# A change to a kernel

A Trainium2 kernel in Tile for eight cores. Each change is traced through the code before it is run; then its result is given, and at the end why.

## The inputs

From the reference program:

~~~python
kernel_name = 'mk_xattn_ffn_d2_seqx_r4_ba8db4'
~~~

The reference program's inputs, by name, type and shape, before any split over the cores:

~~~text
x: bfloat16 [4, 512, 512]
ctx_2048: bfloat16 [4, 512, 512]
mask_Bx1xS2_ff0: bfloat16 [4, 1, 512]
L0_ffn_Wsh_up: bfloat16 [2, 512, 256]
L0_ffn_Wsh_down: bfloat16 [2, 256, 512]
L0_ffn_Wrt_up: bfloat16 [16, 512, 256]
L0_ffn_Wrt_down: bfloat16 [16, 256, 512]
L0_ffn_W_router: bfloat16 [512, 16]
L1_xattn_Wq: bfloat16 [512, 2048]
L1_xattn_Wk: bfloat16 [512, 2048]
L1_xattn_Wv: bfloat16 [512, 2048]
L1_xattn_Wo: bfloat16 [2048, 512]
L1_ffn_W1: bfloat16 [2048, 512]
L1_ffn_W2: bfloat16 [512, 2048]
L1_ffn_W3: bfloat16 [2048, 512]
~~~

## The kernel

This version passes the check below.

~~~python
import functools
import numpy as np
import ml_dtypes
from concourse import bass, mybir
from concourse.libnrt import (
    TRN2_NUM_CORES_PER_NODE,
    PhysicalAddress,
    get_dma_mask_from_physical,
    logical_to_physical_core_id,
)
from concourse.kernels.custom_comms.operand import DstId, remote_transfer
F32 = mybir.dt.float32
I32 = mybir.dt.int32
BF = mybir.dt.bfloat16
AX = mybir.AxisListType
AL = mybir.AluOpType
AF = mybir.ActivationFunctionType
GROUPS = [list(range(8))]
NODE = TRN2_NUM_CORES_PER_NODE
PAIR_SPEC = ("core_a", "core_b")
ALL_SPEC = ("core_a", "core_b", "hbm")
def input_shard_spec():
    return {
        "x": (PAIR_SPEC, "hbm", None),
        "ctx_2048": (PAIR_SPEC, None, None),
        "mask_Bx1xS2_ff0": (PAIR_SPEC, None, None),
        "L1_xattn_Wk": (None, "hbm"),
        "L1_xattn_Wv": (None, "hbm"),
        "L1_ffn_W1": (ALL_SPEC, None),
        "L1_ffn_W2": (ALL_SPEC, None),
        "L1_ffn_W3": (ALL_SPEC, None),
    }
def _hadamard(n):
    h = np.array([[1.0]], dtype=np.float32)
    while h.shape[0] < n:
        h = np.block([[h, h], [h, -h]])
    return h
@functools.cache
def _same_arms():
    return [logical_to_physical_core_id(g, 0, trn_type="TRN2") for g in range(NODE)] == [
        logical_to_physical_core_id(g, 1, trn_type="TRN2") for g in range(NODE)
    ]
def _arm_target(arm, rank):
    lg = arm.logical % NODE
    tgt = lg - lg % 8 + rank
    phys = logical_to_physical_core_id(tgt, arm.node_id_4 & 1, trn_type="TRN2")
    mask = get_dma_mask_from_physical(arm.pa.phys, phys)
    pa = PhysicalAddress.from_phys(phys)
    return DstId(rid=pa.rid, pnc=pa.pnc), [e for e in range(16) if mask >> e & 1]
def kernel(tc, ins, outs):
    nc = tc.nc
    out = outs[0]
    n_arms = NODE if _same_arms() else 4 * NODE
    ident_d = nc.inline_tensor(np.eye(128, dtype=np.float32).astype(ml_dtypes.bfloat16), name="ident_b")
    had_d = nc.inline_tensor(_hadamard(128).astype(ml_dtypes.bfloat16), name="had128")
    sel = np.zeros((16, 16, 128), np.float32)
    for e in range(16):
        sel[e, e, :] = 1.0
    sel_d = nc.inline_tensor(sel.astype(ml_dtypes.bfloat16), name="sel16")
    rt = np.ones((128, 336), np.float32)
    rt[:, 0:128] = np.triu(np.ones((128, 128)), 1)
    rt[:, 256:320] = np.arange(1, 65)
    rt[:, 320:336] = np.arange(16)
    rt_d = nc.inline_tensor(rt.astype(ml_dtypes.bfloat16), name="route")
    from contextlib import ExitStack
    with ExitStack() as st:
        C = st.enter_context(tc.sbuf_pool(name="const", bufs=1))
        wk2 = st.enter_context(tc.sbuf_pool(name="work", bufs=2))
        wk4 = st.enter_context(tc.sbuf_pool(name="work4", bufs=4))
        OV = st.enter_context(tc.sbuf_pool(name="ov", bufs=1))
        turns = {}
        def ov(name, shape, dtype, off):
            return OV.tile(shape, dtype, name=name, tag="%s_%d" % (name, off), offset=off)
        def rot(name, shape, dtype, off, n, size):
            k = turns.get(name, 0)
            turns[name] = k + 1
            return OV.tile(shape, dtype, name=name, tag="%s_%d" % (name, k), offset=off + (k % n) * size)
        KB = 1024
        pmm = st.enter_context(tc.psum_pool(name="pmm", bufs=4))
        ptr = st.enter_context(tc.psum_pool(name="ptr", bufs=2))
        pac = st.enter_context(tc.psum_pool(name="pac", bufs=2))
        ET = mybir.EngineType
        st.enter_context(tc.manual_schedule(engines={ET.PE, ET.Pool, ET.SP}))
        early = ExitStack()
        early.enter_context(tc.manual_schedule(engines={ET.PE, ET.Pool, ET.SP, ET.Activation, ET.DVE}))
        x_bf = ov("x_bf", [128, 2, 512], BF, 90 * KB)
        nc.sync.dma_start(out=x_bf[:], in_=ins["x"][0].rearrange("(t p) f -> p t f", p=128))
        identb = C.tile([128, 128], BF, name="identb")
        nc.scalar.dma_start(out=identb[:], in_=ident_d[:])
        ctx = ov("ctx", [128, 4, 512], BF, 48 * KB)
        ctx_src = ins["ctx_2048"][0].rearrange("(t p) f -> p t f", p=128)
        nc.sync.dma_start(out=ctx[:, 0:2], in_=ctx_src[:, 0:2])
        nc.sync.dma_start(out=ctx[:, 2:4], in_=ctx_src[:, 2:4])
        wk_src = ins["L1_xattn_Wk"][:].rearrange("(c p) f -> p c f", p=128)
        wv_src = ins["L1_xattn_Wv"][:].rearrange("(c p) f -> p c f", p=128)
        Wk = [C.tile([128, 4, 512], BF, name="Wk%d" % i, tag="wkv%d" % i) for i in range(2)]
        Wv = [C.tile([128, 4, 512], BF, name="Wv%d" % i, tag="wkv%d" % (2 + i)) for i in range(2)]
        nc.sync.dma_start(out=Wk[0][:, :, 0:256], in_=wk_src[:, :, 0:256])
        nc.sync.dma_start(out=Wk[0][:, :, 256:512], in_=wk_src[:, :, 256:512])
        nc.sync.dma_start(out=Wk[1][:], in_=wk_src[:, :, 512:1024])
        bias_b = ov("bias_b", [128, 512], BF, 114 * KB)
        nc.sync.dma_start(out=bias_b[:], in_=ins["mask_Bx1xS2_ff0"][0, 0].partition_broadcast(128))
        nc.sync.dma_start(out=Wv[0][:], in_=wv_src[:, :, 0:512])
        nc.sync.dma_start(out=Wv[1][:], in_=wv_src[:, :, 512:1024])
        pid = nc.sync.partition_id()
        hb = nc.sync.snap(pid % 2)
        warm = C.tile([128, 512], BF, name="warm")
        nc.vector.memset(warm[:], 0.0)
        nhalf = C.tile([128, 1], F32, name="nhalf")
        nc.gpsimd.memset(nhalf[:], -0.5)
        ones2 = C.tile([2, 128], F32, name="ones2")
        nc.gpsimd.memset(ones2[:], 1.0)
        amall = C.tile([2, 8, 1], F32, name="amall")
        Kown = C.tile([128, 8, 512], BF, name="Kown")
        Vown = C.tile([128, 4, 1024], BF, name="Vown")
        Kpeer = C.tile([128, 8, 512], BF, name="Kpeer")
        Vpeer = C.tile([128, 4, 1024], BF, name="Vpeer")
        ccA = tc.collective(replica_groups=GROUPS, shared_outs=[amall[:], Kpeer[:], Vpeer[:]], sems=2)
        cc = ccA.__enter__()
        def ln_a(xt):
            s6 = wk4.tile([128, 6], F32, name="s6")
            nc.vector.bn_stats(out=s6[:], in_=xt)
            mv = wk4.tile([128, 2], F32, name="mv")
            nc.vector.bn_aggr(out=mv[:], in_=s6[:])
            rs = wk4.tile([128, 1], F32, name="rs")
            ve = wk4.tile([128, 1], F32, name="ve")
            nc.vector.tensor_scalar(out=ve[:], in0=mv[:, 1:2], scalar1=1e-5, scalar2=None, op0=AL.add)
            nc.gpsimd.tensor_tensor(out=rs[:], in0=ve[:], in1=nhalf[:], op=AL.pow)
            return mv, rs
        def normed(xt, mr, dst):
            nc.vector.tensor_scalar(
                out=dst, in0=xt, scalar1=mr[0][:, 0:1], scalar2=mr[1][:], op0=AL.subtract, op1=AL.mult
            )
        def ln_pre(xt):
            mr = ln_a(xt)
            xn = wk2.tile([128, 512], BF, name="xn")
            normed(xt, mr, xn[:])
            return xn
        def transpose4(src, dst):
            pt = ptr.tile([128, 4, 128], BF, name="pt")
            for c in range(4):
                nc.tensor.transpose(pt[:, c, :], src[:, c * 128 : (c + 1) * 128], identb[:])
            nc.vector.tensor_copy(out=dst, in_=pt[:])
        def ln_post(xn, nm):
            xT = C.tile([128, 4, 128], BF, name="xT" + nm)
            transpose4(xn, xT[:])
            return xT
        pw_ = pac.tile([128, 512], F32, name="acc")
        for i in range(9):
            nc.tensor.matmul(pw_[:], lhsT=warm[:, 0:128], rhs=warm[:], start=True, stop=True)
        identf = C.tile([128, 128], F32, name="identf")
        nc.vector.tensor_copy(out=identf[:], in_=identb[:])
        y = ov("y", [128, 2, 512], F32, 60 * KB)
        am = C.tile([128, 2], F32, name="am")
        s6 = [wk4.tile([128, 6], F32, name="s6") for _ in range(2)]
        st_ = [
            (wk4.tile([128, 2], F32, name="mv"), wk4.tile([128, 1], F32, name="rs")) for _ in range(2)
        ]
        ve = [wk4.tile([128, 1], F32, name="ve") for _ in range(2)]
        for t in range(2):
            nc.vector.bn_stats(out=s6[t][:], in_=x_bf[:, t, :])
        for t in range(2):
            nc.vector.bn_aggr(out=st_[t][0][:], in_=s6[t][:])
        for t in range(2):
            nc.vector.tensor_scalar(out=ve[t][:], in0=st_[t][0][:, 1:2], scalar1=1e-5, scalar2=None, op0=AL.add)
            nc.gpsimd.tensor_tensor(out=st_[t][1][:], in0=ve[t][:], in1=nhalf[:], op=AL.pow)
        nc.vector.tensor_reduce(
            out=am[:, 1:2], in_=ctx[:], axis=AX.XY, op=AL.max, apply_absolute_value=True
        )
        for t in range(2):
            normed(x_bf[:, t, :], st_[t], y[:, t, :])
        nc.vector.tensor_reduce(out=am[:, 0:1], in_=y[:], axis=AX.XY, op=AL.max, apply_absolute_value=True)
        ctxT = ov("ctxT", [128, 4, 512], BF, 68 * KB)
        for k2 in range(2):
            for c2 in range(2):
                pt = (pmm if k2 else ptr).tile([128, 2, 2, 128], BF, name="mm" if k2 else "pt")
                for c in range(2):
                    for k in range(2):
                        cc_ = 2 * c2 + c
                        nc.tensor.transpose(
                            pt[:, c, k, :], ctx[:, 2 * k2 + k, cc_ * 128 : (cc_ + 1) * 128], identb[:]
                        )
                nc.scalar.copy(
                    ctxT[:, 2 * c2 : 2 * c2 + 2, k2 * 256 : (k2 + 1) * 256], pt[:].rearrange("p c k b -> p c (k b)")
                )
        kps = {}
        def k_head(h, c0=0, c1=4):
            if c0 == 0:
                kps[h] = pmm.tile([128, 512], F32, name="mm")
            p = kps[h]
            for c in range(c0, c1):
                nc.tensor.matmul(
                    p[:], lhsT=Wk[h // 4][:, c, (h % 4) * 128 : (h % 4 + 1) * 128], rhs=ctxT[:, c, :],
                    start=c == 0, stop=c == 3,
                )
            if c1 == 4:
                nc.scalar.copy(Kown[:, h, :], p[:])
        def v_part(i):
            hf, kt = i // 4, i % 4
            p = pmm.tile([128, 512], F32, name="mm")
            for c in range(4):
                nc.tensor.matmul(
                    p[:], lhsT=ctxT[:, c, kt * 128 : (kt + 1) * 128], rhs=Wv[hf][:, c, :],
                    start=c == 0, stop=c == 3,
                )
            nc.scalar.copy(Vown[:, kt, hf * 512 : (hf + 1) * 512], p[:])
        pk = [pmm.tile([128, 512], F32, name="mm") for _ in range(2)]
        for k2 in range(2):
            for h in range(2):
                for c in range(4):
                    nc.tensor.matmul(
                        pk[h][:, k2 * 256 : (k2 + 1) * 256], lhsT=Wk[0][:, c, h * 128 : (h + 1) * 128],
                        rhs=ctxT[:, c, k2 * 256 : (k2 + 1) * 256], start=c == 0, stop=c == 3,
                    )
        for h in range(2):
            nc.scalar.copy(Kown[:, h, :], pk[h][:])
        k_head(2)
        k_head(3, 0, 2)
        pam = pac.tile([2, 128], F32, name="acc")
        nc.tensor.matmul(pam[:], lhsT=am[:], rhs=identf[:], start=True, stop=True)
        amloc = C.tile([2, 1], F32, name="amloc")
        nc.vector.tensor_reduce(out=amloc[:], in_=pam[:], axis=AX.X, op=AL.max)
        inc = cc.remote_dma_broadcast_einops(
            amall[:], amloc[:], remote_sem=cc.sems[0], repeat="R p f -> S p R f"
        )
        gate = ov("gate", [2, 1024], BF, 0)
        nc.gpsimd.tensor_copy(out=gate[:, 0:1], in_=amloc[:])
        cc.wait_inc(cc.sems[0], inc, acquire=[amall[:]])
        xb = ov("xb", [128, 2, 512], F32, 64 * KB)
        for t in range(2):
            nc.gpsimd.tensor_tensor(out=xb[:, t, :], in0=x_bf[:, t, :], in1=bias_b[:], op=AL.add)
        k_head(3, 2, 4)
        gm = C.tile([2, 1], F32, name="gm")
        nc.vector.tensor_reduce(out=gm[:], in_=amall[:].rearrange("p a b -> p (a b)"), axis=AX.X, op=AL.max)
        gd = C.tile([2, 2], F32, name="gd")
        nc.vector.tensor_scalar(out=gd[:], in0=identf[0:2, 0:2], scalar1=gm[:, 0:1], scalar2=None, op0=AL.mult)
        k_head(4)
        pg = pac.tile([128, 2], F32, name="acc")
        nc.tensor.matmul(pg[:], lhsT=ones2[:], rhs=gd[:], start=True, stop=True)
        gb = C.tile([128, 2], F32, name="gb")
        nc.vector.tensor_scalar(out=gb[:], in0=pg[:], scalar1=1e-12, scalar2=None, op0=AL.max)
        rg = C.tile([128, 2], F32, name="rg")
        nc.vector.reciprocal(rg[:], gb[:])
        VK = float(2 ** 20 + 1)
        sv = C.tile([128, 2], F32, name="sv")
        nc.vector.tensor_scalar(out=sv[:], in0=rg[:], scalar1=448.0, scalar2=None, op0=AL.mult)
        inv = C.tile([128, 1], F32, name="inv")
        nc.vector.tensor_scalar(
            out=inv[:], in0=gb[:, 0:1], scalar1=gb[:, 1:2], scalar2=1.0 / (448.0 * 448.0), op0=AL.mult, op1=AL.mult
        )
        def load_up(name, src, off):
            u = ov(name, [128, 4, 256], BF, off * KB)
            nc.sync.dma_start(out=u[:], in_=src.rearrange("(c p) f -> p c f", p=128))
            return u
        def load_down(name, src, off):
            d = ov(name, [128, 2, 512], BF, off * KB)
            nc.sync.dma_start(out=d[:], in_=src.rearrange("(c p) f -> p c f", p=128))
            return d
        su, sd, ru, rd = [], [], [], []
        su.append(load_up("su0", ins["L0_ffn_Wsh_up"][0], 0))
        Wr = C.tile([128, 4, 16], BF, name="Wr")
        nc.sync.dma_start(out=Wr[:], in_=ins["L0_ffn_W_router"][:].rearrange("(c p) f -> p c f", p=128))
        cst = C.tile([128, 336], BF, name="cst")
        nc.sync.dma_start(out=cst[:], in_=rt_d[:])
        W2 = ov("W2", [64, 2048], BF, 56 * KB)
        nc.sync.dma_start(out=W2[:], in_=ins["L1_ffn_W2"][:])
        W13 = ov("W13", [128, 2, 2, 512], BF, 52 * KB)
        nc.sync.dma_start(out=W13[:, 0], in_=ins["L1_ffn_W1"][:].rearrange("(t p) f -> p t f", p=128))
        su.append(load_up("su1", ins["L0_ffn_Wsh_up"][1], 2))
        nc.sync.dma_start(out=W13[:, 1], in_=ins["L1_ffn_W3"][:].rearrange("(t p) f -> p t f", p=128))
        had = C.tile([128, 128], BF, name="had")
        nc.sync.dma_start(out=had[:], in_=had_d[:])
        for i in range(2):
            sd.append(load_down("sd%d" % i, ins["L0_ffn_Wsh_down"][i], 4 + 2 * i))
        for e in range(16):
            ru.append(load_up("ru%d" % e, ins["L0_ffn_Wrt_up"][e], 8 + 2 * e))
        Wq = C.tile([128, 2, 4, 1024], BF, name="Wq")
        wq_src = ins["L1_xattn_Wq"][:].rearrange("(c p) f -> p c f", p=128)
        ctxq = ov("ctxq", [128, 4, 512], BF, 72 * KB)
        xq = ov("xq", [128, 2, 512], BF, 92 * KB)
        M0 = float(1.5 * 2 ** 14)
        def q_scale(src, k):
            z = rot("qz", [128, 512], F32, 98 * KB, 6, 2 * KB)
            nc.scalar.activation(z[:], src, AF.Copy, scale=sv[:, k : k + 1])
            return z
        def q_pool_a(z):
            t1 = rot("qt", [128, 512], F32, 110 * KB, 2, 2 * KB)
            nc.scalar.mul(t1[:], z[:], VK)
            d = rot("qd", [128, 512], F32, 76 * KB, 6, 2 * KB)
            nc.gpsimd.tensor_tensor(out=d[:], in0=t1[:], in1=z[:], op=AL.subtract)
            return t1, d
        def q_pool(z):
            t1, d = q_pool_a(z)
            nc.gpsimd.tensor_tensor(out=d[:], in0=t1[:], in1=d[:], op=AL.subtract)
            return d
        def q_a(z):
            d = rot("qd", [128, 512], F32, 76 * KB, 6, 2 * KB)
            nc.vector.scalar_tensor_tensor(
                out=d[:], in0=z[:], scalar=VK, in1=z[:], op0=AL.mult, op1=AL.subtract
            )
            return d
        def q_b(z, d):
            nc.vector.scalar_tensor_tensor(
                out=d[:], in0=z[:], scalar=VK, in1=d[:], op0=AL.mult, op1=AL.subtract
            )
        def q_c(d, dst):
            nc.vector.tensor_scalar(out=dst, in0=d[:], scalar1=M0, scalar2=M0, op0=AL.add, op1=AL.subtract)
        def q_d(dst):
            nc.vector.tensor_scalar(out=dst, in0=dst, scalar1=448.0, scalar2=-448.0, op0=AL.min, op1=AL.max)
        xqT = ov("xqT", [128, 2, 4, 128], BF, 94 * KB)
        x1 = C.tile([128, 2, 512], F32, name="x1")
        def l0_mm(t):
            p = pac.tile([128, 512], F32, name="acc")
            for n, c in enumerate((0, 3, 2, 1)):
                nc.tensor.matmul(p[:], lhsT=xqT[:, t, c, :], rhs=ctxq[:, c, :], start=n == 0, stop=n == 3)
            return p
        def l0_add(t, p):
            nc.vector.scalar_tensor_tensor(
                out=x1[:, t, :], in0=p[:], scalar=inv[:, 0:1], in1=xb[:, t, :], op0=AL.mult, op1=AL.add
            )
        zx = q_scale(y[:, 0, :], 0)
        dx = q_a(zx)
        z3 = q_scale(ctx[:, 3, :], 1)
        d3 = q_pool(z3)
        q_b(zx, dx)
        z0 = q_scale(ctx[:, 0, :], 1)
        q_c(dx, xq[:, 0, :])
        d0 = q_a(z0)
        q_d(xq[:, 0, :])
        q_b(z0, d0)
        k_head(5)
        z2 = q_scale(ctx[:, 2, :], 1)
        d2 = q_pool(z2)
        z1 = q_scale(ctx[:, 1, :], 1)
        k_head(6)
        q_c(d0, ctxq[:, 0, :])
        q_c(d3, ctxq[:, 3, :])
        d1 = q_a(z1)
        q_d(ctxq[:, 0, :])
        q_d(ctxq[:, 3, :])
        q_b(z1, d1)
        zy = q_scale(y[:, 1, :], 0)
        k_head(7)
        ty, dy = q_pool_a(zy)
        transpose4(xq[:, 0, :], xqT[:, 0])
        v_part(0)
        q_c(d1, ctxq[:, 1, :])
        q_c(d2, ctxq[:, 2, :])
        q_d(ctxq[:, 1, :])
        q_d(ctxq[:, 2, :])
        v_part(1)
        nc.vector.tensor_tensor(out=dy[:], in0=ty[:], in1=dy[:], op=AL.subtract)
        v_part(2)
        v_part(3)
        px = l0_mm(0)
        q_c(dy, xq[:, 1, :])
        q_d(xq[:, 1, :])
        l0_add(0, px)
        v_part(4)
        pt = ptr.tile([128, 4, 128], BF, name="pt")
        for c in range(4):
            nc.tensor.transpose(pt[:, c, :], xq[:, 1, c * 128 : (c + 1) * 128], identb[:])
        nc.scalar.copy(xqT[:, 1], pt[:])
        mr0 = ln_a(x1[:, 0, :])
        v_part(5)
        px = l0_mm(1)
        xn0 = [wk2.tile([128, 512], BF, name="xn"), wk2.tile([128, 512], BF, name="xn")]
        normed(x1[:, 0, :], mr0, xn0[0][:])
        l0_add(1, px)
        v_part(6)
        xT0 = [ln_post(xn0[0], "b0"), None]
        mr1 = ln_a(x1[:, 1, :])
        wsend = ov("wsend", [128, 3, 1024], BF, 84 * KB)
        def w13_T(w):
            pt = pmm.tile([128, 4, 2, 128], BF, name="mm")
            for c in range(4):
                for hh in range(2):
                    nc.tensor.transpose(pt[:, c, hh, :], W13[:, w, hh, c * 128 : (c + 1) * 128], identb[:])
            nc.scalar.copy(wsend[:, w, :], pt[:].rearrange("p a b c -> p (a b c)"))
        w2t = ov("w2t", [128, 1024], BF, 96 * KB)
        def w2_T():
            pt = pmm.tile([128, 16, 64], BF, name="mm")
            for a in range(16):
                nc.tensor.transpose(pt[:, a, :], W2[:, a * 128 : (a + 1) * 128], identb[0:64, 0:64])
            nc.scalar.copy(w2t[:], pt[:].rearrange("p a b -> p (a b)"))
        CAP = 64
        mask, gate_v, lgs, exs, nms, pls = {}, {}, {}, {}, {}, {}
        def router_mm(t):
            pls[t] = ptr.tile([128, 16], F32, name="pt")
            for c in range(4):
                nc.tensor.matmul(pls[t][:], lhsT=xT0[t][:, c, :], rhs=Wr[:, c, :], start=c == 0, stop=c == 3)
        def router_a(t):
            lgs[t] = wk2.tile([128, 16], F32, name="lg")
            nc.vector.tensor_copy(out=lgs[t][:], in_=pls[t][:])
            m8 = wk2.tile([128, 8], F32, name="m8")
            nc.vector.max(out=m8[:], in_=lgs[t][:])
            mask[t] = wk2.tile([128, 16], BF, name="mask")
            nc.vector.tensor_scalar(out=mask[t][:], in0=lgs[t][:], scalar1=m8[:, 1:2], scalar2=None, op0=AL.is_ge)
            nms[t] = wk2.tile([128, 1], F32, name="nm")
            nc.vector.tensor_scalar(out=nms[t][:], in0=m8[:, 0:1], scalar1=-1.0, scalar2=None, op0=AL.mult)
        def router_exp(t):
            exs[t] = (wk2.tile([128, 16], F32, name="ex"), wk2.tile([128, 1], F32, name="sm"))
            nc.scalar.activation(exs[t][0][:], lgs[t][:], AF.Exp, bias=nms[t][:, 0:1], accum_out=exs[t][1][:])
        def router_b(t):
            rsm = wk2.tile([128, 1], F32, name="rsm")
            nc.vector.reciprocal(rsm[:], exs[t][1][:])
            gate_v[t] = wk2.tile([128, 16], BF, name="g2")
            nc.vector.scalar_tensor_tensor(
                out=gate_v[t][:], in0=exs[t][0][:], scalar=rsm[:, 0:1], in1=mask[t][:], op0=AL.mult, op1=AL.mult
            )
        tri, ones_b, slots = cst[:, 0:128], cst[:, 128:256], cst[:, 256:320]
        ppos, posm = {}, {}
        def positions_mm(t):
            p = ptr.tile([128, 2, 16], F32, name="pt")
            ppos[t] = p
            if t == 0:
                nc.tensor.matmul(p[:, 0, :], lhsT=tri, rhs=mask[0][:], start=True, stop=True)
            else:
                nc.tensor.matmul(p[:, 0, :], lhsT=ones_b, rhs=mask[0][:], start=True, stop=False)
                nc.tensor.matmul(p[:, 0, :], lhsT=tri, rhs=mask[1][:], start=False, stop=True)
                nc.tensor.matmul(p[:, 1, :], lhsT=ones_b, rhs=mask[0][:], start=True, stop=False)
                nc.tensor.matmul(p[:, 1, :], lhsT=ones_b, rhs=mask[1][:], start=False, stop=True)
        def positions(t):
            posm[t] = wk2.tile([128, 16], BF, name="posm")
            nc.vector.scalar_tensor_tensor(
                out=posm[t][:], in0=ppos[t][:, 0, :], scalar=1.0, in1=mask[t][:], op0=AL.add, op1=AL.mult
            )
        D = [ov("D%d" % t, [128, 16, 64], BF, (40 + 2 * t) * KB) for t in range(2)]
        Dg = [ov("Dg%d" % t, [128, 16, 64], BF, (44 + 2 * t) * KB) for t in range(2)]
        XT = [ov("XT%d" % h, [128, 4, 512], BF, (98 + 4 * h) * KB) for h in range(2)]
        GT = [ov("GT%d" % t, [128, 8, 128], BF, (106 + 2 * t) * KB) for t in range(2)]
        def one_hot(t, h):
            es = slice(8 * h, 8 * h + 8)
            nc.vector.tensor_tensor(
                out=D[t][:, es, :], in0=slots.unsqueeze(1).to_broadcast([128, 8, 64]),
                in1=posm[t][:, es].unsqueeze(2).to_broadcast([128, 8, 64]), op=AL.is_equal,
            )
        def gated(t):
            nc.gpsimd.tensor_tensor(
                out=Dg[t][:], in0=D[t][:], in1=gate_v[t][:].unsqueeze(2).to_broadcast([128, 16, 64]), op=AL.mult
            )
        pdis = {}
        def dispatch(h, c, t):
            if t == 0:
                pdis[h, c] = pmm.tile([128, 512], F32, name="mm")
            nc.tensor.matmul(
                pdis[h, c][:], lhsT=xn0[t][:, c * 128 : (c + 1) * 128],
                rhs=D[t][:, 8 * h : 8 * h + 8, :].rearrange("p a b -> p (a b)"), start=t == 0, stop=t == 1,
            )
            if t == 1:
                if c % 2 == 1:
                    nc.scalar.copy(XT[h][:, c, :], pdis[h, c][:])
                else:
                    nc.vector.tensor_copy(out=XT[h][:, c, :], in_=pdis[h, c][:])
        def combine_T(t):
            p = ptr.tile([128, 8, 128], BF, name="pt")
            for k in range(8):
                nc.tensor.transpose(
                    p[:, k, :], Dg[t][:, 2 * k : 2 * k + 2, :].rearrange("p a b -> p (a b)"), identb[:]
                )
            nc.vector.tensor_copy(out=GT[t][:], in_=p[:])
        mid = [ov("mid%d" % g, [128, 4, 2, 64], BF, (110 + g) * KB) for g in range(4)]
        def routed_up(g):
            p = pmm.tile([128, 4, 2, 64], F32, name="mm")
            for k in range(4):
                e = 4 * g + k
                for j in range(2):
                    for c in range(4):
                        nc.tensor.matmul(
                            p[:, k, j, :], lhsT=ru[e][:, c, j * 128 : (j + 1) * 128],
                            rhs=XT[e // 8][:, c, (e % 8) * 64 : (e % 8 + 1) * 64], start=c == 0, stop=c == 3,
                        )
            nc.scalar.activation(mid[g][:], p[:], AF.Gelu)
        ysb = {}
        def routed_down(p):
            y_ = pmm.tile([128, 512], F32, name="mm")
            for j in range(2):
                for q in range(2):
                    e = 2 * p + q
                    nc.tensor.matmul(
                        y_[q * 64 : (q + 1) * 64, :], lhsT=mid[e // 4][:, e % 4, j, :], rhs=rd[e][:, j, :],
                        start=j == 0, stop=j == 1,
                    )
            ysb[p] = ov("ysb%d" % p, [128, 512], BF, (24 + p) * KB)
            if p % 2 == 0:
                nc.scalar.copy(ysb[p][:], y_[:])
            else:
                nc.vector.tensor_copy(out=ysb[p][:], in_=y_[:])
        yacc = {}
        def combine(p, t):
            nc.tensor.matmul(yacc[t][:], lhsT=GT[t][:, p, :], rhs=ysb[p][:], start=False, stop=p == 7)
        sups, smid = {}, {}
        def shared_up(i, t):
            if t == 0:
                sups[i] = pac.tile([128, 2, 256], F32, name="acc")
            for j in range(2):
                for c in range(4):
                    nc.tensor.matmul(
                        sups[i][:, j, t * 128 : (t + 1) * 128], lhsT=su[i][:, c, j * 128 : (j + 1) * 128],
                        rhs=xT0[t][:, c, :], start=c == 0, stop=c == 3,
                    )
        def shared_act(i):
            smid[i] = ov("smid%d" % i, [128, 2, 256], BF, (48 + i) * KB)
            nc.scalar.activation(smid[i][:], sups[i][:], AF.Gelu)
        def shared_down(i, t):
            if i == 0:
                yacc[t] = pac.tile([128, 512], F32, name="acc")
            for j in range(2):
                nc.tensor.matmul(
                    yacc[t][:], lhsT=smid[i][:, j, t * 128 : (t + 1) * 128], rhs=sd[i][:, j, :],
                    start=(i == 0 and j == 0), stop=False,
                )
        w2_T()
        router_mm(0)
        v_part(7)
        router_a(0)
        normed(x1[:, 1, :], mr1, xn0[1][:])
        shared_up(0, 0)
        positions_mm(0)
        router_exp(0)
        positions(0)
        w13_T(0)
        xT0[1] = ln_post(xn0[1], "b1")
        shared_up(1, 0)
        router_b(0)
        router_mm(1)
        shared_up(0, 1)
        router_a(1)
        one_hot(0, 0)
        router_exp(1)
        shared_up(1, 1)
        positions_mm(1)
        positions(1)
        one_hot(1, 0)
        one_hot(0, 1)
        gated(0)
        router_b(1)
        one_hot(1, 1)
        gated(1)
        for i in range(2):
            shared_act(i)
        for c in range(4):
            dispatch(0, c, 0)
        for c in range(4):
            dispatch(0, c, 1)
        key = C.tile([1, 16], F32, name="key")
        nc.vector.scalar_tensor_tensor(
            out=key[:], in0=ppos[1][0:1, 1, :], scalar=16.0, in1=cst[0:1, 320:336], op0=AL.mult, op1=AL.add
        )
        top = C.tile([1, 8], F32, name="top")
        nc.vector.max(out=top[:], in_=key[:])
        flagi = C.tile([1, 1], I32, name="flagi")
        nc.vector.tensor_copy(out=flagi[:], in_=top[:, 0:1])
        early.close()
        fw = [ov("fw%d" % i, [128, 16, 64], F32, (76 + 4 * i) * KB) for i in range(2)]
        def fwht_w2():
            for hf in range(2):
                p = ptr.tile([128, 512], F32, name="pt")
                nc.tensor.matmul(p[:], lhsT=had[:], rhs=w2t[:, hf * 512 : (hf + 1) * 512], start=True, stop=True)
                nc.scalar.mul(
                    fw[0][:, hf * 8 : (hf + 1) * 8, :].rearrange("p a b -> p (a b)"), p[:],
                    float(1.0 / np.sqrt(2048.0)),
                )
            cur = 0
            for s in range(4):
                h = 1 << s
                src = fw[cur][:].rearrange("p (g two h) d -> p g two (h d)", two=2, h=h)
                if s < 3:
                    dst = fw[1 - cur][:].rearrange("p (g two h) d -> p g two (h d)", two=2, h=h)
                else:
                    dst = wsend[:, 2, :].rearrange("p (g two hd) -> p g two hd", two=2, hd=h * 64)
                nc.gpsimd.tensor_tensor(out=dst[:, :, 0, :], in0=src[:, :, 0, :], in1=src[:, :, 1, :], op=AL.add)
                nc.gpsimd.tensor_tensor(
                    out=dst[:, :, 1, :], in0=src[:, :, 0, :], in1=src[:, :, 1, :], op=AL.subtract
                )
                cur = 1 - cur
        CUTS = ((0, 4), (4, 8))
        fin = [C.tile([128, 8, 256], BF, name="fin%d" % i, tag="wkv%d" % i)[:] for i in range(4)]
        junk = C.tile([128, 2], F32, name="junk")
        for e in range(8):
            rd.append(load_down("rd%d" % e, ins["L0_ffn_Wrt_down"][e], 60 + 2 * e))
        nc.sync.dma_start(out=Wq[:, 0], in_=wq_src[:, :, bass.ds(hb * 1024, 1024)])
        for i in range(2):
            shared_down(i, 0)
        for c in range(4):
            dispatch(1, c, 0)
            dispatch(1, c, 1)
        fwht_w2()
        routed_up(0)
        routed_up(1)
        for e in range(8, 16):
            rd.append(load_down("rd%d" % e, ins["L0_ffn_Wrt_down"][e], 8 + 2 * (e - 8)))
        nc.sync.dma_start(out=Wq[:, 1], in_=wq_src[:, :, bass.ds((1 - hb) * 1024, 1024)])
        combine_T(0)
        combine_T(1)
        routed_up(2)
        routed_up(3)
        for p in range(8):
            routed_down(p)
        Wo = ov("Wo", [128, 2, 8, 512], BF, 48 * KB)
        wo_src = ins["L1_xattn_Wo"][:]
        for arm in tc.SwitchCoreId([mybir.EngineType.Pool], n=n_arms):
            dst, eng = _arm_target(arm, (arm.logical % 8) ^ 1)
            eng = eng[: len(eng) // 2 * 2]
            half = len(eng) // 2
            kv_inc = 2 * half
            tr = []
            for es, s_, d_ in ((eng[:half], Kown, Kpeer), (eng[half:], Vown, Vpeer)):
                tr.append(
                    remote_transfer(
                        dst_ids=[dst], dma_engine_mask=sum(1 << e for e in es),
                        remote_sem=cc.sems[1].sem,
                        src=s_[:].rearrange("p a b -> p (a b)"), dst=d_[:].rearrange("p a b -> p (a b)"),
                    )
                )
            cc.remote_dma_fused(tr)
        cc.wait_inc(cc.sems[1], kv_inc, acquire=[Kpeer[:], Vpeer[:]])
        ccA.__exit__(None, None, None)
        for p in range(8):
            combine(p, 0)
        for i in range(2):
            shared_down(i, 1)
        for p in range(8):
            combine(p, 1)
        w13_T(1)
        over = nc.values_load(flagi[0:1, 0:1], min_val=0, max_val=256 * 16 + 15)
        with tc.If(over > CAP * 16 + 15, preferred_fallthrough_block=False):
            more = wk2.tile([1, 8], F32, name="more")
            nc.vector.tensor_scalar(out=more[:], in0=top[:], scalar1=CAP * 16 + 15.5, scalar2=None, op0=AL.is_gt)
            nmore = wk2.tile([1, 1], F32, name="nmore")
            nc.vector.tensor_reduce(out=nmore[:], in_=more[:], axis=AX.X, op=AL.add)
            nmi = wk2.tile([1, 1], I32, name="nmi")
            nc.vector.tensor_copy(out=nmi[:], in_=nmore[:])
            ids = wk2.tile([1, 8], I32, name="ids")
            nc.vector.tensor_copy(out=ids[:], in_=top[:])
            nc.vector.tensor_scalar(out=ids[:], in0=ids[:], scalar1=15, scalar2=None, op0=AL.bitwise_and)
            gT = wk2.tile([16, 256], BF, name="gT")
            for t in range(2):
                rg = wk2.tile([128, 16], BF, name="rg")
                nc.vector.scalar_tensor_tensor(
                    out=rg[:], in0=posm[t][:], scalar=CAP + 0.5, in1=gate_v[t][:], op0=AL.is_gt, op1=AL.mult
                )
                pgt = ptr.tile([16, 128], BF, name="pt")
                nc.tensor.transpose(pgt[:], rg[:], identb[:])
                nc.vector.tensor_copy(out=gT[:, t * 128 : (t + 1) * 128], in_=pgt[:])
            n_more = nc.values_load(nmi[0:1, 0:1], min_val=0, max_val=8)
            with tc.For_i(0, n_more, 1) as it:
                e = nc.values_load(ids[0:1, bass.ds(it, 1)], min_val=0, max_val=15)
                u = ov("fu", [128, 4, 256], BF, 32 * KB)
                d = ov("fd", [128, 2, 512], BF, 34 * KB)
                sl = ov("fs", [16, 128], BF, 36 * KB)
                nc.sync.dma_start(
                    out=u[:], in_=ins["L0_ffn_Wrt_up"][bass.ds(e, 1)].rearrange("o (c p) f -> p (o c) f", p=128)
                )
                nc.sync.dma_start(out=sl[:], in_=sel_d[:, bass.ds(e, 1), :].rearrange("k o f -> k (o f)"))
                nc.sync.dma_start(
                    out=d[:], in_=ins["L0_ffn_Wrt_down"][bass.ds(e, 1)].rearrange("o (c p) f -> p (o c) f", p=128)
                )
                pu = pmm.tile([128, 2, 256], F32, name="mm")
                for t in range(2):
                    for j in range(2):
                        for c in range(4):
                            nc.tensor.matmul(
                                pu[:, j, t * 128 : (t + 1) * 128], lhsT=u[:, c, j * 128 : (j + 1) * 128],
                                rhs=xT0[t][:, c, :], start=c == 0, stop=c == 3,
                            )
                pgb = ptr.tile([128, 256], F32, name="pt")
                nc.tensor.matmul(pgb[:], lhsT=sl[:], rhs=gT[:], start=True, stop=True)
                fm = ov("fm", [128, 2, 256], BF, 50 * KB)
                nc.scalar.activation(fm[:], pu[:], AF.Gelu)
                for j in range(2):
                    nc.vector.tensor_tensor(out=fm[:, j, :], in0=fm[:, j, :], in1=pgb[:], op=AL.mult)
                for t in range(2):
                    r = pmm.tile([128, 512], F32, name="mm")
                    for j in range(2):
                        nc.tensor.matmul(
                            r[:], lhsT=fm[:, j, t * 128 : (t + 1) * 128], rhs=d[:, j, :], start=j == 0, stop=j == 1
                        )
                    nc.vector.tensor_tensor(out=x1[:, t, :], in0=r[:], in1=x1[:, t, :], op=AL.add)
        ln1 = ExitStack()
        ln1.enter_context(tc.manual_schedule(engines={ET.PE, ET.Pool, ET.SP, ET.Activation, ET.DVE}))
        nc.scalar.activation(junk[:, 0:1], mid[3][:, 0, 0, 0:1], AF.Exp)
        x2 = C.tile([128, 2, 512], F32, name="x2")
        nc.vector.tensor_tensor(out=x2[:, 0, :], in0=yacc[0][:], in1=x1[:, 0, :], op=AL.add)
        xn1 = [ln_pre(x2[:, 0, :])]
        for s_, off in ((0, hb * 1024), (1, (1 - hb) * 1024)):
            nc.sync.dma_start(
                out=Wo[:, s_], in_=wo_src[bass.ds(off, 1024), :].rearrange("(c p) f -> p c f", p=128)
            )
        xT1 = [C.tile([128, 4, 128], BF, name="xTc0"), None]
        pt = ptr.tile([128, 4, 128], BF, name="pt")
        for c in range(4):
            nc.tensor.transpose(pt[:, c, :], xn1[0][:, c * 128 : (c + 1) * 128], identb[:])
        nc.scalar.copy(xT1[0][:, 0:2], pt[:, 0:2])
        nc.vector.tensor_copy(out=xT1[0][:, 2:4], in_=pt[:, 2:4])
        nc.vector.tensor_tensor(out=x2[:, 1, :], in0=yacc[1][:], in1=x1[:, 1, :], op=AL.add)
        xn1.append(ln_pre(x2[:, 1, :]))
        ln1.close()
        x3 = ov("x3", [128, 2, 512], F32, 88 * KB)
        qT = ov("qT", [128, 2, 16, 128], BF, 64 * KB)
        oT = ov("oT", [128, 2, 16, 128], BF, 72 * KB)
        SC = float(1.0 / np.sqrt(128.0))
        qp = {}
        def q_head(t, h):
            if h % 4 == 0:
                if t == 0 and h % 8 == 4:
                    qp[t] = ptr.tile([128, 4, 128], F32, name="pt")
                else:
                    qp[t] = pmm.tile([128, 4, 128], F32, name="mm")
            p = qp[t]
            for c in range(4):
                nc.tensor.matmul(
                    p[:, h % 4, :], lhsT=Wq[:, h // 8, c, (h % 8) * 128 : (h % 8 + 1) * 128],
                    rhs=xT1[t][:, c, :], start=c == 0, stop=c == 3,
                )
            if h % 4 == 3:
                nc.scalar.mul(qT[:, t, h - 3 : h + 1, :], p[:], SC)
        pns, pTs, pos = {}, {}, {}
        def scores(t, h):
            Kt = (Kown if h < 8 else Kpeer)[:, h % 8, :]
            p = pmm.tile([128, 512], F32, name="mm")
            nc.tensor.matmul(p[:], lhsT=qT[:, t, h, :], rhs=Kt, start=True, stop=True)
            nmx = wk4.tile([128, 1], F32, name="nmx")
            nc.vector.tensor_reduce(out=nmx[:], in_=p[:], axis=AX.X, op=AL.max, negate=True)
            pe = rot("pe", [128, 512], BF, 94 * KB, 4, KB)
            ssum = wk4.tile([128, 1], F32, name="ssum")
            nc.scalar.activation(pe[:], p[:], AF.Exp, bias=nmx[:, 0:1], accum_out=ssum[:])
            rsu = wk4.tile([128, 1], F32, name="rsu")
            nc.vector.reciprocal(rsu[:], ssum[:])
            pn = rot("pn", [128, 512], BF, 98 * KB, 6, KB)
            nc.gpsimd.tensor_scalar(
                out=pn[:], in0=pe[:], scalar1=rsu[:, 0:1], scalar2=1.0, op0=AL.mult, op1=AL.mult
            )
            pns[t, h] = pn
        def probs_T(t, j):
            ptt = ptr.tile([128, 2, 4, 128], BF, name="pt")
            for k in range(2):
                for c in range(4):
                    nc.tensor.transpose(ptt[:, k, c, :], pns[t, 2 * j + k][:, c * 128 : (c + 1) * 128], identb[:])
            pT = rot("pT", [128, 2, 4, 128], BF, 104 * KB, 3, 2 * KB)
            nc.vector.tensor_copy(out=pT[:], in_=ptt[:])
            pTs[t, j] = pT
        def av(t, j):
            if j % 2 == 0:
                pos[t] = pac.tile([128, 4, 128], F32, name="acc")
            po = pos[t]
            for k in range(2):
                h = 2 * j + k
                Vt = Vown if h < 8 else Vpeer
                for c in range(4):
                    nc.tensor.matmul(
                        po[:, h % 4, :], lhsT=Vt[:, c, (h % 8) * 128 : (h % 8 + 1) * 128],
                        rhs=pTs[t, j][:, k, c, :], start=c == 0, stop=c == 3,
                    )
            if j % 2 == 1:
                g = j // 2
                nc.scalar.copy(oT[:, t, g * 4 : (g + 1) * 4, :], po[:])
        pw = {}
        def wo(t, hs):
            for h in hs:
                if h == 0:
                    pw[t] = pmm.tile([128, 512], F32, name="mm")
                nc.tensor.matmul(
                    pw[t][:], lhsT=oT[:, t, h, :], rhs=Wo[:, h // 8, h % 8, :], start=h == 0, stop=h == 15
                )
        def attn_out(t):
            nc.vector.tensor_tensor(out=x3[:, t, :], in0=pw[t][:], in1=x2[:, t, :], op=AL.add)
            return ln_pre(x3[:, t, :])
        steps = [(t, j) for t in range(2) for j in range(8)]
        fill = {i: [] for i in range(16)}
        q1 = list(range(16))
        for i, n in zip(range(2, 12), (2, 2, 2, 2, 2, 2, 1, 1, 1, 1)):
            for _ in range(n):
                fill[i].append(functools.partial(q_head, 1, q1.pop(0)))
        for i, hs in ((12, (0, 4)), (13, (4, 8)), (14, (8, 12)), (15, (12, 16))):
            fill[i].append(functools.partial(wo, 0, range(*hs)))
        xn2 = [None, None]
        def score_pair(i):
            t, j = steps[i]
            scores(t, 2 * j)
            scores(t, 2 * j + 1)
        def q_group(g):
            for h in range(4 * g, 4 * g + 4):
                q_head(0, h)
        q_group(0)
        q_group(1)
        score_pair(0)
        q_group(2)
        score_pair(1)
        xT1[1] = ln_post(xn1[1], "c1")
        q_group(3)
        wall = ov("wall", [128, 8, 3, 1024], BF, 0 * KB)
        ccB = tc.collective(
            replica_groups=GROUPS, shared_outs=[wall[:]] + fin, sems=4
        )
        cc = ccB.__enter__()
        inc = cc.remote_dma_broadcast_einops(
            wall[:].rearrange("p r w f -> p r (w f)"), wsend[:].rearrange("p w f -> p (w f)"),
            remote_sem=cc.sems[0], repeat="R p f -> S p R f",
        )
        cc.wait_inc(cc.sems[0], inc, acquire=[wall[:]])
        for i in range(2, 16 + 2):
            if i < 16:
                score_pair(i)
                for f in fill[i]:
                    f()
                if i == 15:
                    xn2[0] = attn_out(0)
            probs_T(*steps[i - 2])
            if i >= 3:
                av(*steps[i - 3])
        nc.scalar.activation(junk[:, 1:2], pns[1, 15][:, 0:1], AF.Silu)
        wo(1, range(0, 8))
        xT2 = [ln_post(xn2[0], "d0"), None]
        wo(1, range(8, 12))
        av(*steps[15])
        fin_src = ov("fin_src", [128, 2, 512], BF, 92 * KB)
        hid = [ov("hid%d" % t, [128, 16, 128], BF, (80 + 4 * t) * KB) for t in range(2)]
        def ffn_up(t, g):
            pg_ = pmm.tile([128, 4, 128], F32, name="mm")
            pl_ = pmm.tile([128, 4, 128], F32, name="mm")
            for w, p in ((0, pg_), (1, pl_)):
                for k in range(4):
                    hc = g * 4 + k
                    for c in range(4):
                        lo = c * 256 + (hc % 2) * 128
                        nc.tensor.matmul(
                            p[:, k, :], lhsT=wall[:, hc // 2, w, lo : lo + 128], rhs=xT2[t][:, c, :],
                            start=c == 0, stop=c == 3,
                        )
            sg = rot("sg", [128, 4, 128], BF, 110 * KB, 4, KB)
            nc.scalar.activation(sg[:], pg_[:], AF.Silu)
            nc.vector.tensor_tensor(out=hid[t][:, g * 4 : (g + 1) * 4, :], in0=sg[:], in1=pl_[:], op=AL.mult)
        def ffn_down(t, r0, nr, ks, pd):
            for a in ks:
                nc.tensor.matmul(
                    pd[:].rearrange("p (r d) -> p r d", r=nr), lhsT=hid[t][:, a, :],
                    rhs=wall[:, r0 : r0 + nr, 2, a * 64 : (a + 1) * 64], start=a == 0, stop=a == 15,
                )
        dsts = out[:].rearrange("b (s t p) f -> t p (b s) f", t=2, p=128)
        def send(t, lo, n, dst_tiles, sem):
            k = len(dst_tiles)
            w = n // k
            def engines(src, dst_phys):
                m = get_dma_mask_from_physical(src, dst_phys)
                es = [e for e in range(16) if m >> e & 1]
                return es[: min(len(es), 8) // k * k]
            for arm in tc.SwitchCoreId([mybir.EngineType.Pool, mybir.EngineType.SP], n=n_arms):
                r = arm.logical % 8
                lg_ = arm.logical % NODE
                phys = [
                    logical_to_physical_core_id(lg_ - lg_ % 8 + q, arm.node_id_4 & 1, trn_type="TRN2")
                    for q in range(8)
                ]
                if r:
                    pa = PhysicalAddress.from_phys(phys[0])
                    es = engines(arm.pa.phys, phys[0])
                    per = len(es) // k
                    cc.remote_dma_fused(
                        [
                            remote_transfer(
                                dst_ids=[DstId(rid=pa.rid, pnc=pa.pnc)],
                                dma_engine_mask=sum(1 << e for e in es[q * per : (q + 1) * per]),
                                remote_sem=sem.sem, src=fin_src[:, t, lo + q * w : lo + (q + 1) * w],
                                dst=f[:, r, 0:w],
                            )
                            for q, f in enumerate(dst_tiles)
                        ]
                    )
                else:
                    nc.sync.dma_start(
                        out=dsts[t][:, 0, lo : lo + n], in_=fin_src[:, t, lo : lo + n]
                    )
                    total = sum(len(engines(phys[q], phys[0])) for q in range(1, 8))
                    cc.wait_inc(sem, total, acquire=list(dst_tiles))
                    for q, f in enumerate(dst_tiles):
                        nc.sync.dma_start(
                            out=dsts[t][:, 1:8, lo + q * w : lo + (q + 1) * w], in_=f[:, 1:8, 0:w]
                        )
        ffn_up(0, 0)
        wo(1, range(12, 16))
        xn2[1] = attn_out(1)
        ffn_up(0, 1)
        ffn_up(0, 2)
        xT2[1] = ln_post(xn2[1], "d1")
        ffn_up(0, 3)
        ffn_up(1, 0)
        pd = pac.tile([128, 512], F32, name="acc")
        ffn_down(0, 0, 8, range(16), pd)
        nc.vector.tensor_tensor(out=fin_src[:, 0, :], in0=pd[:], in1=x3[:, 0, :], op=AL.add)
        send(0, 0, 512, fin[0:2], cc.sems[1])
        for g in range(1, 4):
            ffn_up(1, g)
        for q, (r0, r1) in enumerate(CUTS):
            pd = pac.tile([128, (r1 - r0) * 64], F32, name="acc")
            ffn_down(1, r0, r1 - r0, range(16), pd)
            sl = slice(r0 * 64, r1 * 64)
            nc.vector.tensor_tensor(out=fin_src[:, 1, sl], in0=pd[:], in1=x3[:, 1, sl], op=AL.add)
            send(1, r0 * 64, (r1 - r0) * 64, fin[2 + q : 3 + q], cc.sems[2 + q])
        ccB.__exit__(None, None, None)
~~~

## The check

Each version is built for the chip and then run in the instruction-level simulator with its race detector on. The run must end, and the outputs must be finite and agree with the reference within bounds. A version can fail by a data race, a semaphore race, a deadlock, NaN or inf, wrong values, a read of memory that it has not written, or a refusal by the build. The simulator fills memory that was never written with NaN and refuses most reads of bytes that still belong to an earlier tile. Tile gives a tile its slot at its first write; tiles of one tag take their slots in the order in which the code first writes them, while other ready work may be reordered; a deadlock over slots is found when the kernel is built.

## Change 1, to the kernel above

~~~diff
--- before.py
+++ after.py
@@ -342,8 +342,8 @@
         zy = q_scale(y[:, 1, :], 0)
         k_head(7)
         ty, dy = q_pool_a(zy)
+        v_part(0)
         transpose4(xq[:, 0, :], xqT[:, 0])
-        v_part(0)
         q_c(d1, ctxq[:, 1, :])
         q_c(d2, ctxq[:, 2, :])
         q_d(ctxq[:, 1, :])
@@ -622,7 +622,24 @@
             shared_down(i, 1)
         for p in range(8):
             combine(p, 1)
-        w13_T(1)
+        ln1 = ExitStack()
+        ln1.enter_context(tc.manual_schedule(engines={ET.PE, ET.Pool, ET.SP, ET.Activation, ET.DVE}))
+        nc.scalar.activation(junk[:, 0:1], mid[3][:, 0, 0, 0:1], AF.Exp)
+        x2 = C.tile([128, 2, 512], F32, name="x2")
+        xT1 = [C.tile([128, 4, 128], BF, name="xTc0"), None]
+        def first_tile():
+            nc.vector.tensor_tensor(out=x2[:, 0, :], in0=yacc[0][:], in1=x1[:, 0, :], op=AL.add)
+            xn = ln_pre(x2[:, 0, :])
+            pt = ptr.tile([128, 4, 128], BF, name="pt")
+            for c in range(4):
+                nc.tensor.transpose(pt[:, c, :], xn[:, c * 128 : (c + 1) * 128], identb[:])
+            nc.scalar.copy(xT1[0][:, 0:2], pt[:, 0:2])
+            nc.vector.tensor_copy(out=xT1[0][:, 2:4], in_=pt[:, 2:4])
+        first_tile()
+        for s_, off in ((0, hb * 1024), (1, (1 - hb) * 1024)):
+            nc.sync.dma_start(
+                out=Wo[:, s_], in_=wo_src[bass.ds(off, 1024), :].rearrange("(c p) f -> p c f", p=128)
+            )
         over = nc.values_load(flagi[0:1, 0:1], min_val=0, max_val=256 * 16 + 15)
         with tc.If(over > CAP * 16 + 15, preferred_fallthrough_block=False):
             more = wk2.tile([1, 8], F32, name="more")
@@ -677,22 +694,8 @@
                             r[:], lhsT=fm[:, j, t * 128 : (t + 1) * 128], rhs=d[:, j, :], start=j == 0, stop=j == 1
                         )
                     nc.vector.tensor_tensor(out=x1[:, t, :], in0=r[:], in1=x1[:, t, :], op=AL.add)
-        ln1 = ExitStack()
-        ln1.enter_context(tc.manual_schedule(engines={ET.PE, ET.Pool, ET.SP, ET.Activation, ET.DVE}))
-        nc.scalar.activation(junk[:, 0:1], mid[3][:, 0, 0, 0:1], AF.Exp)
-        x2 = C.tile([128, 2, 512], F32, name="x2")
-        nc.vector.tensor_tensor(out=x2[:, 0, :], in0=yacc[0][:], in1=x1[:, 0, :], op=AL.add)
-        xn1 = [ln_pre(x2[:, 0, :])]
-        for s_, off in ((0, hb * 1024), (1, (1 - hb) * 1024)):
-            nc.sync.dma_start(
-                out=Wo[:, s_], in_=wo_src[bass.ds(off, 1024), :].rearrange("(c p) f -> p c f", p=128)
-            )
-        xT1 = [C.tile([128, 4, 128], BF, name="xTc0"), None]
-        pt = ptr.tile([128, 4, 128], BF, name="pt")
-        for c in range(4):
-            nc.tensor.transpose(pt[:, c, :], xn1[0][:, c * 128 : (c + 1) * 128], identb[:])
-        nc.scalar.copy(xT1[0][:, 0:2], pt[:, 0:2])
-        nc.vector.tensor_copy(out=xT1[0][:, 2:4], in_=pt[:, 2:4])
+            first_tile()
+        xn1 = [None]
         nc.vector.tensor_tensor(out=x2[:, 1, :], in0=yacc[1][:], in1=x1[:, 1, :], op=AL.add)
         xn1.append(ln_pre(x2[:, 1, :]))
         ln1.close()
@@ -783,6 +786,7 @@
             for h in range(4 * g, 4 * g + 4):
                 q_head(0, h)
         q_group(0)
+        w13_T(1)
         q_group(1)
         score_pair(0)
         q_group(2)
~~~

### Trace

1. The diff, in order.
   - Hunk 1: `v_part(0)` moves ahead of `transpose4(xq[:, 0, :], xqT[:, 0])`. Touches PE order, a `pmm` "mm" slot, a `ptr` "pt" slot, `Vown`.
   - Hunk 2: `w13_T(1)` leaves the place after `combine(p, 1)`. The `ln1` manual schedule, the junk `AF.Exp`, `x2`, `xT1`, `first_tile()` and both `Wo` DMAs now come before `values_load(flagi...)` and the `tc.If`.
   - Hunk 3: the old copy after the `If` goes; `first_tile()` is repeated at the end of the `If` body; `xn1 = [None]`.
   - Hunk 4: `w13_T(1)` appears after `q_group(0)`. It reads `W13[:, 1]`, takes a "mm" slot and writes `wsend[:, 1, :]`.

2. Hunk 1. `v_part(0)` reads `ctxT[:, c, 0:128]` and `Wv[0]`, neither of which comes from `transpose4`. The transposes need `xq[:, 0, :]`, finished by `q_d(xq[:, 0, :])` well before on DVE. The evacuations sit on different engines: `nc.scalar.copy(Vown...)` on ACT, `tensor_copy` on DVE. The "mm" sequence and the "pt" sequence each keep their own order, because only one tile of each tag is involved. Closed.

3. Does `first_tile()` outside the `If` have its inputs? `yacc[0]` gets `start=True` from `shared_down(0, 0)`, then `shared_down(1, 0)`, then `combine(p, 0)` for p 0..7 with `stop=p == 7`. All precede. `x1[:, 0, :]` was written by `l0_add(0, px)`. So `x2[:, 0]` is formed from written bytes. The add takes one PSUM input (`yacc[0]`) and one SBUF input, which the Trainium skill's PSUM page allows for VectorE. `xT1[0]` gets columns 0:2 from ACT and 2:4 from DVE, both out of the same `pt` bank; the PSUM page warns that two engines on one bank collide, and Tile orders same-bank pairs within a tensor.

4. Does the repeat inside the `If` give the overflow path its result? The loop adds into `x1[:, t, :]`, then `first_tile()` rewrites `x2[:, 0, :]` from the new `x1` and `yacc[0]`, still held in `pac`, and rewrites `xT1[0]`. `x2[:, 1, :]` is formed after the `If`. `xn1[0]` is not read afterwards; only `xn1[1]` goes to `ln_post(xn1[1], "c1")`. The arithmetic holds on both paths.

5. The addresses of the moved `Wo` writes. `Wo = ov("Wo", [128, 2, 8, 512], BF, 48 * KB)`: 2·8·512·2 = 16384 bytes, so 48..64 KB. Tiles that lie there:
   - `smid0`, `smid1` at 48 and 49 KB, 1 KB each; last read in `shared_down(1, 1)`, ahead of the DMAs.
   - `fm` at 50 KB, 2·256·2 = 1 KB, so 50..51 KB, inside the `If` loop.
   - `W13` at 52 KB: 2·2·512·2 = 4096 bytes, so 52..56 KB.
   - `W2` at 56..60 KB; read by `w2_T()` long before.
   - `rd0`, `rd1` at 60..64 KB; read by `routed_down(0)`, before.
   Before the change, all users of these bytes came earlier in the code than the first `Wo` write. Two now do not: `W13` and `fm`.

6. `W13` against `Wo`. Is there still a reader of `W13` after the `Wo` DMA? Yes: `nc.tensor.transpose(pt[:, c, hh, :], W13[:, w, hh, ...], identb[:])` with w = 1, now after `q_group(0)`. The tile's release depends on all its accessors, these eight transposes included. The first `Wo` write needs 48..64 KB, so it needs that release. `Wo[:, 0]` covers 48..56 KB, so already the first DMA needs it.

7. Could the DMA simply wait on SP until PE reaches the transposes? The DMA stands on SP, which is manually scheduled, before `values_load(flagi...)` and the `tc.If`. The transposes stand on PE, also manually scheduled, after the `If`. The `If` is a discrete unit, and on these manually scheduled engines what precedes it must be placed before it and what follows after it. The DMA therefore has to obtain its bytes before the `If` is placed, while the release comes only from instructions placed after it. The scheduler has no way to move the transposes ahead: PE's order is fixed and they stand behind the `If` in it. That is a cycle over slots, independent of data.

8. Might the DMA be allowed to overwrite `W13` instead? Tile gives a slot at the first write and holds it until the release that depends on every accessor; the overwrite would have to happen against a live tile. The printed rules give waiting, not overwriting.

9. `fm` against `Wo`. Inside the loop `nc.scalar.activation(fm[:], pu[:], AF.Gelu)` is the first write of `fm`, at 50..51 KB, within `Wo[:, 0]` (48..56 KB). `Wo` is read last by `wo(1, range(12, 16))` near the end of the kernel. So `fm` inside the `If` needs a release of `Wo` that follows from PE work after the `If`. Even with step 6 set aside, this is a second cycle, and it exists at build time whether or not the branch is taken, because the block is scheduled either way. The other overflow tiles `fu` (32..34), `fd` (34..36) and `fs` (36 KB) lie outside `Wo`.

10. Remaining places. `w13_T(1)` writes `wsend[:, 1, :]` at 86..88 KB before the broadcast `cc.remote_dma_broadcast_einops(wall..., wsend...)`, so the send itself still has its data in order. `x3` (88..92) and `hid` (80..88) overlap `wsend` (84..90) but are written after the broadcast. The extra "mm" tile between `q_group(0)` and `q_group(1)` is evacuated by one ACT copy; no dependence runs back to it. Semaphores and increments are unchanged.

11. Weighing. The two cycles of steps 7 and 9 are met while the kernel is scheduled, before any simulated instruction runs, and hold on every schedule since PE and SP orders are fixed and the `If` separates the sides. A stale read of `W13` bytes would be the alternative only if the slot were handed over early, which the release rule forbids. The forecast is a deadlock over slots found at build.

Verdict before the run: it deadlocks (chance of passing: 3 in 100).

### Result

The version deadlocked.

~~~text
concourse.bass_interp.DeadlockException: Deadlock detected!
Tile Wo_951 (needed by I-1510, InstDMACopy from kernel.py::640) is waiting for a slot of tag 'Wo_49152' of pool 'ov' (bufs=1); live tiles on the bytes of that tag's free slots: W13_283.
If tiles on the same bytes must be live at the same time, give one of them other bytes, for example with offset= or a larger ring window.
Core 0, ins I-1511, InstDMACopy from kernel.py::640 deadlocked waiting for instruction I-1510, InstDMACopy from kernel.py::640 to start in instruction I-1511
Core 0, ins I-1517, InstTensorLoad from kernel.py::643 deadlocked waiting for instruction I-1511, InstDMACopy from kernel.py::640 to start in instruction I-1517
Core 0, ins I-1520, InstRegisterAlu from kernel.py::643 deadlocked waiting for instruction I-1517, InstTensorLoad from kernel.py::643 to start in instruction I-1520
Core 0, ins I-1522, InstRegisterAlu from kernel.py::643 deadlocked waiting for instruction I-1517, InstTensorLoad from kernel.py::643 to start in instruction I-1522
Core 0, ins I-1526, BassTileConditionalBlock from kernel.py::644 deadlocked 
~~~

## Trying a fix

Steps 6 and 7: `Wo_951`, needed by I-1510, waits for live `W13_283` on the bytes of tag `Wo_49152`. Step 9 found `fm` next. The W3 half needs bytes outside `Wo`: 114 KB, after `bias_b`. `fm` fits at 37 KB, past `fs`.

~~~diff
--- before.py
+++ after.py
@@ -265,8 +265,8 @@
         W2 = ov("W2", [64, 2048], BF, 56 * KB)
         nc.sync.dma_start(out=W2[:], in_=ins["L1_ffn_W2"][:])
-        W13 = ov("W13", [128, 2, 2, 512], BF, 52 * KB)
-        nc.sync.dma_start(out=W13[:, 0], in_=ins["L1_ffn_W1"][:].rearrange("(t p) f -> p t f", p=128))
+        W13 = [ov("W13_%d" % w, [128, 2, 512], BF, off * KB) for w, off in ((0, 52), (1, 114))]
+        nc.sync.dma_start(out=W13[0][:], in_=ins["L1_ffn_W1"][:].rearrange("(t p) f -> p t f", p=128))
         su.append(load_up("su1", ins["L0_ffn_Wsh_up"][1], 2))
-        nc.sync.dma_start(out=W13[:, 1], in_=ins["L1_ffn_W3"][:].rearrange("(t p) f -> p t f", p=128))
+        nc.sync.dma_start(out=W13[1][:], in_=ins["L1_ffn_W3"][:].rearrange("(t p) f -> p t f", p=128))
         had = C.tile([128, 128], BF, name="had")
         nc.sync.dma_start(out=had[:], in_=had_d[:])
@@ -376,5 +376,5 @@
             for c in range(4):
                 for hh in range(2):
-                    nc.tensor.transpose(pt[:, c, hh, :], W13[:, w, hh, c * 128 : (c + 1) * 128], identb[:])
+                    nc.tensor.transpose(pt[:, c, hh, :], W13[w][:, hh, c * 128 : (c + 1) * 128], identb[:])
             nc.scalar.copy(wsend[:, w, :], pt[:].rearrange("p a b c -> p (a b c)"))
         w2t = ov("w2t", [128, 1024], BF, 96 * KB)
@@ -684,5 +684,5 @@
                 pgb = ptr.tile([128, 256], F32, name="pt")
                 nc.tensor.matmul(pgb[:], lhsT=sl[:], rhs=gT[:], start=True, stop=True)
-                fm = ov("fm", [128, 2, 256], BF, 50 * KB)
+                fm = ov("fm", [128, 2, 256], BF, 37 * KB)
                 nc.scalar.activation(fm[:], pu[:], AF.Gelu)
                 for j in range(2):
~~~

The first half of `W13` ends with `w13_T(0)`; the second, at 114 to 116 KB, waits only for `bias_b`, whose last reads are the earlier `xb` adds. `fm` at 37 to 38 KB follows `ru14` and precedes `wall`. No later tile then holds `Wo` back. The new risk is space: the `ov` pool grows from 115 to 116 KB, and the other pools come to about 87 KB, below the usable 208 KB. Chance of passing: 87 in 100.

The patched version passed the check.

The passing run confirms that the build no longer stalls once the W3 half of `W13` and `fm` lie outside `Wo`; the patched version was not run on a chip. The patch cures the fault for the check and keeps the change whole. It gives up 1 KB and lets the W3 load, with the SP loads behind it, wait for the `xb` adds. No run tested the `fm` hunk alone.

## Why change 1 failed

A slot is refused while a tile is live on its bytes, as the message shows, and the language rule schedules an `If` as one unit. Where the engines of both are manually scheduled, as SP and PE are here, a first write placed before the `If` can therefore not use the bytes of an earlier tile whose last reader stands behind it. In the passing kernel `w13_T(1)` stood before the `If` and the `Wo` DMAs after it, with `fm` released in between.

On a chip. The build stops while the instructions are being ordered, so no program exists and nothing reaches a chip.

The trace in hindsight. The forecast was right, and steps 6 and 7 decided it. Step 5's list of tiles in 48 to 64 KB leaves out `ctx` (48 to 52 KB) and `y` (60 to 64 KB), both last read early, so its count of two offenders stands. The result settles step 8's doubt: the build waits for the live tile and does not overwrite it. Step 9's second cycle is not reported and was not run alone, so it is likely only; the patched version no longer has it, since `fm` moves to 37 KB.

To carry over. When a first write to a tile at a fixed offset is moved ahead of a `tc.If`, or a reader is moved behind it, list every tile on the same bytes. Check that the last access of each tile first written earlier comes before the block, and that no tile first written inside the block shares bytes with a tile that is still used behind it. A tile first written after the last use of the moved one is no obstacle.
